# A change to a kernel

A Trainium2 kernel in raw Bass. Each change is traced through the code before it is run; then its result is given, and at the end why.

## The inputs

From the reference program:

~~~python
kernel_name = 'mk_conv_preact_d2_conv_nchw32_b2112d'
_drawn_inputs = setup_inputs
def setup_inputs(seed: int = 0):
    np.random.seed(seed)
    _w = jnp.asarray
    def _rec_inputs():
        import jax
        import jax.numpy as jnp
        _gk = jax.random.key(seed)
        x = -4.117e-05 + 1 * jax.random.normal(jax.random.fold_in(_gk, 1), (8, 32, 512, 512), jnp.float32)
        return x
    x = _rec_inputs()
    def _L0_conv_setup():
        import jax, jax.numpy as jnp
        import numpy as np
        KSIZE = 5
        SIGMA = 1.0
        def _gauss_kernel1d(k: int, sigma: float) -> jnp.ndarray:
            half = (k - 1) * 0.5
            xs = np.linspace(-half, half, k)
            pdf = np.exp(-0.5 * (xs / sigma) ** 2)
            return jnp.asarray(pdf / pdf.sum(), dtype=jnp.float32)
        key = jax.random.key(seed)
        x = jax.random.normal(key, (16, 32, 512, 512), dtype=jnp.float32)
        return {'x': x}
    _L0_conv_all = _L0_conv_setup()
    _L0_conv_in = {k: v for k, v in _L0_conv_all.items() if k in ()}
    del _L0_conv_all
    def _L1_conv_setup():
        import jax, jax.numpy as jnp
        import numpy as np
        NUM_BITS = 8
        QMIN = -2.0 ** (NUM_BITS - 1) + 1.0
        QMAX = 2.0 ** (NUM_BITS - 1) - 1.0
        RUN_MIN, RUN_MAX = (-1.0, 1.0)
        KERNEL, STRIDE, PAD = (3, 1, 1)
        _scale_in = max(max(abs(RUN_MAX), abs(RUN_MIN)) / QMAX, 1e-08)
        INPUT_SCALE = float(2.0 ** np.round(np.log2(_scale_in)))
        def _ste_quant(x, scale):
            xs = x / scale
            return xs + jax.lax.stop_gradient(jnp.round(jnp.clip(xs, QMIN, QMAX)) - xs)
        def _weight_scale(w):
            s = jnp.maximum(jnp.maximum(jnp.abs(jnp.max(w)), jnp.abs(jnp.min(w))) / QMAX, 1e-08)
            return 2.0 ** jnp.round(jnp.log2(s))
        def _adder2d(qx, qw):
            N = qx.shape[0]
            Cout = qw.shape[0]
            patches = jax.lax.conv_general_dilated_patches(qx, (KERNEL, KERNEL), (STRIDE, STRIDE), [(PAD, PAD), (PAD, PAD)])
            _, K, Ho, Wo = patches.shape
            pr = patches.reshape(N, K, Ho * Wo)
            wf = qw.reshape(Cout, K)
            def per_out(wk):
                return -jnp.sum(jnp.abs(pr - wk[None, :, None]), axis=1)
            out = jax.lax.map(jax.checkpoint(per_out), wf)
            return jnp.transpose(out, (1, 0, 2)).reshape(N, Cout, Ho, Wo)
        key = jax.random.key(seed)
        kx, kw = jax.random.split(key)
        x = jax.random.normal(kx, (16, 32, 128, 128), dtype=jnp.float32)
        weight = jax.random.normal(kw, (32, 32, 3, 3), dtype=jnp.float32)
        return {'x': x, 'weight': weight}
    _L1_conv_all = _L1_conv_setup()
    _L1_conv_in = {k: v for k, v in _L1_conv_all.items() if k in ('weight', )}
    del _L1_conv_all
    return {
        "x": x,
        "L1_conv_weight": _L1_conv_in["weight"],
    }
def setup_inputs(seed=0):
    import zlib
    import numpy as np
    out = dict(_drawn_inputs(seed))
    spreads = {}
    factors = {'L1_conv_weight': 2.744}
    for name, (base, spread) in spreads.items():
        noise = np.random.default_rng([zlib.crc32(name.encode()), seed]).standard_normal(out[name].shape)
        drawn = base * np.exp(spread * noise) if base else spread * noise
        out[name] = jnp.asarray(drawn.astype(out[name].dtype))
    for name, factor in factors.items():
        out[name] = (out[name] * factor).astype(out[name].dtype)
    return out
~~~

## The kernel

This version passes the check below. Parts that the changes do not touch are left out, as marked.

~~~python
import concourse.bass as bass
from concourse import mybir
from contextlib import ExitStack
import numpy as np
F32 = mybir.dt.float32
BF16 = mybir.dt.bfloat16
I32 = mybir.dt.int32
I16 = mybir.dt.int16
ALU = mybir.AluOpType
ACT = mybir.ActivationFunctionType
AX = mybir.AxisListType.X
P = 128
N_IMG, C, H, W = 8, 32, 512, 512
BANDS = 4
GROUP_C = 2
TILES = GROUP_C * BANDS
N_GROUPS = N_IMG * C // GROUP_C
XP = W + 4
QP = W + 2
GROUP_N = TILES * W
ROWS = 16
CHUNKS = P // ROWS
N_CHUNKS = N_IMG * CHUNKS
FU = 4
UNITS = C // FU
TAPS = 9
PER_UNIT = FU * TAPS
HALF = UNITS * PER_UNIT // 2
FEAT = ROWS * QP
XT = (ROWS + 2) * QP
QUAD = 4
SETS = 2
RPB = ROWS // QUAD // SETS
UNIT_COLS = RPB * W
MAKERS = (
    "DDDADDDADDDDADDDDADDDADDDADDDADDDDAD",
    "DDADDADDDDADDDDADDDADDDADDDADDDADDDA",
    "DDDDADDDADDADDDADDADDDADDDADDDADDDAD",
    "DDADDDADDDDADDDADDDADDDADDDADDDDDADD",
    "ADDDADDDDADDDADDDADDDDADDDADDDADDDDA",
    "DDDADDADDDDADDDADDDDADDDADDDADDDADDD",
    "ADDDADDDADDDADDDADADDDDADDDADDDADDDD",
    "ADDADDDADDDDADDDADDDADDDADDDADDDDDAD",
)
ORDER = "".join(MAKERS)
N_D, N_A = ORDER.count("D"), ORDER.count("A")
D_SLOTS, A_SLOTS = 4, 2
AHEAD = C // GROUP_C + 2
EPS = 1e-5
Q_SCALE = 128.0
QMAX = 127.0
MAGIC = 1.5 * 2.0 ** 23
BLUR_BANKS = 3
S_HI, S_LO = 2 * UNITS, 0
def blur_taps():
    at = np.linspace(-2.0, 2.0, 5)
    pdf = np.exp(-0.5 * at ** 2)
    return (pdf / pdf.sum()).astype(np.float32)
def slot_of(who, slots):
    total = ORDER.count(who)
    table = []
    for n in range(total):
        slot = n % slots
        if n >= slots:
            before = n - slots
        else:
            before = max(m for m in range(total) if m % slots == slot) - total
        table.append((slot, before + 1))
    return table
def shape_constants():
    k = blur_taps().astype(np.float64)
    own = np.zeros((3, P, P))
    for kind in range(3):
        for out in range(P):
            for d in range(-2, 3):
# ... lines 76 to 84 left out
                own[kind, row, out] += k[d + 2]
    blur = np.stack([own * k[s] for s in range(3)]).transpose(2, 0, 1, 3).reshape(P, 9 * P)
    halo = np.zeros((2, 5, 2, P))
    for s in range(5):
        for r in range(2):
            for out in range(P):
                above, below = (r - 2) - out, P + r - out
                if -2 <= above <= 2:
                    halo[0, s, r, out] = k[above + 2] * k[s]
                if -2 <= below <= 2:
                    halo[1, s, r, out] = k[below + 2] * k[s]
    halo_m = np.zeros((P, P))
    halo_m[:20] = halo.reshape(20, P)
    ident = np.eye(P)
    mean = np.full((P, P), 1.0 / P)
    mean_sq = np.full((P, P), 1.0 / P / 1.0)
    sel = np.zeros((BANDS, C, SETS, FU + 1, SETS, FU, BANDS))
    for b in range(BANDS):
        for s in range(SETS):
            for f in range(FU):
                sel[b, :, s, f, s, f, b] = -2.0 / Q_SCALE
            sel[b, :, s, FU, s, :, b] = -1.0 / Q_SCALE
    band_sum = np.zeros((BANDS, C, QUAD, SETS, FU, BANDS))
    for b in range(BANDS):
        band_sum[b, :, :, :, :, b] = 1.0
    pick = np.zeros((QUAD, SETS, FU, BANDS, FU))
    for f in range(FU):
        pick[:, :, f, :, f] = 1.0 / Q_SCALE
    sign = np.zeros((P, UNITS, FU, TAPS))
    for u in range(UNITS):
        for tap in range(TAPS):
# ... lines 116 to 119 left out
SEL_COLS = SETS * (FU + 1) * 32
KEPT_COLS = 9 * P + 4 * P
SETUP_COLS = P + SEL_COLS + FU + C * TAPS
CONST_COLS = KEPT_COLS + SETUP_COLS
def build(nc, x, weight, consts, out):
    taps = blur_taps().astype(np.float64)
    blur_sum = float(taps.sum() ** 2)
    x1_dram = nc.dram_tensor("x1_scratch", (N_IMG, C, H, W), F32, kind="Internal").ap()
    q_dram = nc.dram_tensor("q_scratch", (N_IMG * C, H + 2, QP), BF16, kind="Internal").ap()
# ... lines 129 to 134 left out
    with ctx:
        def sb(name, shape, dt):
            return ctx.enter_context(nc.sbuf_tensor(name, shape, dt))
        def sem(name):
            return ctx.enter_context(nc.semaphore(name))
        xt = sb("xt", [P, 2 * XT], BF16)
        feat_d = sb("feat_d", [P, D_SLOTS, FEAT], BF16)
        feat_a = sb("feat_a", [P, A_SLOTS, FEAT], BF16)
        res = sb("res", [P, 2, UNIT_COLS], F32)
        s_hi = sb("s_hi", [P, UNIT_COLS], BF16)
        s_lo = sb("s_lo", [P, UNIT_COLS], BF16)
        qw = sb("qw", [P, C * TAPS], F32)
        neg_qw = sb("neg_qw", [P, C * TAPS], F32)
        sel = sb("sel", [P, SETS * (FU + 1), 32], BF16)
        ident_bf = sb("ident_bf", [P, P], BF16)
        bias = sb("bias", [P, UNITS], F32)
        xin = sb("xin", [P, 2, TILES, XP], F32)
        halo = sb("halo", [20, BANDS, W], F32)
        q_int = sb("q_int", [P, TILES, XP], I16)
        kept = sb("kept", [P, KEPT_COLS], F32)
        centre = sb("centre", [P, 3, P], F32)
        x_stats = sb("x_stats", [P, 2], F32)
        x1_stats = sb("x1_stats", [P, 2], F32)
        stats6 = sb("stats6", [P, TILES, 6], F32)
        stats6_x1 = sb("stats6_x1", [P, TILES, 6], F32)
        moment = sb("moment", [P, 5], F32)
        neg_half = sb("neg_half", [P, 1], F32)
        spread = sb("spread", [P, 4], F32)
        coef1 = sb("coef1", [P, 2, 3], F32)
        coef2 = sb("coef2", [P, 2], F32)
        small = sb("small", [P, 8], F32)
        q_out = q_int[:, :, :].bitcast(BF16)
        q_rows = q_out[:, :, 1:1 + QP]
        blur_m = kept[:, 0:9 * P].rearrange("p (s k m) -> p s k m", s=3, k=3)
# ... lines 169 to 182 left out
        sums = ctx.enter_context(nc.psum_tensor("sums", [P, 2, UNIT_COLS], F32))
        blurred = ctx.enter_context(nc.psum_tensor("blurred", [P, BLUR_BANKS, W], F32))
        scal = ctx.enter_context(nc.psum_tensor("scal", [P, W], F32))
# ... lines 186 to 191 left out
        x_loaded, reflected, halo_loaded = sem("x_loaded"), sem("reflected"), sem("halo_loaded")
        x_seen, x1_seen, act_step = sem("x_seen"), sem("x1_seen"), sem("act_step")
        sum1, sum2, copied1, copied2 = sem("sum1"), sem("sum2"), sem("copied1"), sem("copied2")
        spread1, spread2, coefs1_ready, coefs2_ready = sem("spread1"), sem("spread2"), sem("coefs1_ready"), sem("coefs2_ready")
        pool_step, centre_ready = sem("pool_step"), sem("centre_ready")
        tile_blurred, x1_ready, x1_stored = sem("tile_blurred"), sem("x1_ready"), sem("x1_stored")
        q_int_ready, q_ready, q_stored = sem("q_int_ready"), sem("q_ready"), sem("q_stored")
        kept_loaded, setup_loaded, w_loaded = sem("kept_loaded"), sem("setup_loaded"), sem("w_loaded")
        border_clear, border_stored = sem("border_clear"), sem("border_stored")
        passed = sem("passed")
        setup_v, setup_t, neg_ready = sem("setup_v"), sem("setup_t"), sem("neg_ready")
        block = ctx.enter_context(nc.Block())
        FINISH_AT = 1
        EVICT_AT = 6
        S_STEPS = (106, 110, 114, 118, 122, 126, 130, 134, 138)
        S_HI_STEP = 8
        S_TAKE_STEP = 10
        S_LO_STEP = 13
        MEAN_STEPS = (90, 98, 113, 121)
        COPY_STEPS = (96, 103, 119, 126)
        CENTRE_STEP = 133
        BLUR_STEPS = (1, 3, 5, 7, 9, 11, 13, 15, 17, 19, 21, 23, 25, 27, 29, 31, 34, 36, 38, 40, 42, 44, 46, 48, 50, 52, 54, 56, 58, 60,
            62, 64, 67, 69, 71, 73, 75, 77, 79, 81, 83, 85, 87, 89, 91, 93, 95, 98)
        X1_STEPS = (17, 29, 42, 55, 67, 80, 93, 106)
        QUANTISE_STEP = 136
        CLIP_STEP = 141
        FIRST_MEANS = (26, 30, 4, 7)
        X_STATS_STEPS = (78, 81, 84, 87)
        X1_STATS_STEPS = (40, 64, 88, 109)
        D_TABLE, A_TABLE = slot_of("D", D_SLOTS), slot_of("A", A_SLOTS)
        PREP_CHUNKS = (N_GROUPS - AHEAD) // 2
        def wait_counted(engine, semaphore, count):
            engine.wait_ge(semaphore, count)
            engine.sem_inc(passed, 1)
        @block.sync
        def _(sync):
            def load_x(g, p):
                sync.dma_start(xin[:, p, :, 2:2 + W], x_tiles[:, bass.ds(g * TILES, TILES), :]).then_inc(x_loaded, 16)
            def load_halo(p, ch):
                t = ch * BANDS
                for s in range(5):
                    sync.dma_start(halo[2 * s:2 * s + 2, 1:4, :], xin[P - 2:P, p, t:t + 3, s:s + W]).then_inc(halo_loaded, 16)
                    sync.dma_start(halo[10 + 2 * s:12 + 2 * s, 0:3, :], xin[0:2, p, t + 1:t + 4, s:s + W]).then_inc(halo_loaded, 16)
            def halo_first(g, p, blurred_before):
                wait_counted(sync, reflected, 4 * g + 4)
                if blurred_before is not None:
                    wait_counted(sync, tile_blurred, blurred_before)
                load_halo(p, 0)
            def halo_second(g, p):
                wait_counted(sync, tile_blurred, 8 * g + 4)
                load_halo(p, 1)
            def store_x1(g, p):
                wait_counted(sync, x1_ready, 8 * g + 8)
                sync.dma_start(x1_tiles_v[:, bass.ds(g * TILES, TILES), :], xin[:, p, :, 2:2 + W]).then_inc(x1_stored, 16)
            def next_x(g, p, following):
                wait_counted(sync, q_int_ready, g + 1)
                wait_counted(sync, x1_stored, 16 * g + 16)
                load_x(following, p)
            def store_q(g):
                wait_counted(sync, q_ready, g + 1)
                for ch in range(GROUP_C):
                    sync.dma_start(q_dram[bass.ds(g * GROUP_C + ch, 1), 1:1 + H, :].rearrange("c (b k) w -> k (c b) w", k=P),
                                   q_rows[:, ch * BANDS:(ch + 1) * BANDS, :]).then_inc(q_stored, 16)
            def load_chunk(k):
                img, part, slot = k // CHUNKS, k % CHUNKS, k % 2
                for b in range(BANDS):
                    sync.dma_start(xt[C * b:C * b + C, bass.ds(slot * XT, XT)],
                                   q_flat[bass.ds(img * C, C), bass.ds(part * FEAT + b * P * QP, XT)]).then_inc(xt_loaded, 16)
            def unit_rows(rows, k, u, j, s):
                return rows[bass.ds((k // CHUNKS) * (C * BANDS) + u * (FU * BANDS), FU * BANDS),
                            bass.ds((k % CHUNKS) * (ROWS * W) + (SETS * j + s) * UNIT_COLS, UNIT_COLS)]
            def unit_part(u, j, s):
                at = 32 * j + FU * BANDS * s
                return res[at:at + FU * BANDS, u % 2, :]
            def load_res(k, u):
                for j in range(QUAD):
                    for s in range(SETS):
                        sync.dma_start(unit_part(u, j, s), unit_rows(x1_rows, k, u, j, s)).then_inc(res_loaded[u % 2], 16)
            def store_unit(k, u):
                wait_counted(sync, sums_free, UNITS * k + (u + 3))
                for j in range(QUAD):
                    for s in range(SETS):
                        sync.dma_start(unit_rows(out_rows, k, u, j, s), unit_part(u, j, s)).then_inc(out_stored[u % 2], 16)
                wait_counted(sync, out_stored[u % 2], (UNITS // 2 * k + (u // 2 + 1)) * (16 * QUAD * SETS))
# ... lines 276 to 293 left out
            sync.wait_ge(border_stored, 16 * N_IMG)
            sync.wait_ge(q_stored, 32 * (C // GROUP_C))
            load_chunk(0)
            store_x1(AHEAD - 1, (AHEAD - 1) % 2)
# ... lines 298 to 300 left out
            store_q(AHEAD - 1)
            def iteration(k, half, prep, last):
                g = 2 * k + half + AHEAD
                for v in range(UNITS // 2):
                    u = half * (UNITS // 2) + v
                    if prep and v == 1:
                        halo_second(g, half)
                    if prep and v == 3:
                        halo_first(g + 1, 1 - half, 8 * g + 8)
                        store_x1(g, half)
                        next_x(g, half, (g + 2) % N_GROUPS)
                        store_q(g)
                    store_unit(k, u)
                    if u + 2 < UNITS:
                        load_res(k, u + 2)
                    elif not last:
                        load_res(k + 1, u + 2 - UNITS)
            def chunks(first, end, prep, last):
                with sync.Fori(first, end) as k:
                    if not last:
                        if prep:
                            wait_counted(sync, q_stored, 32 * (2 * k + AHEAD))
                        else:
                            sync.wait_ge(q_stored, 32 * N_GROUPS)
                        wait_counted(sync, xt_loaded, 64 * k + 64)
                        load_chunk(k + 1)
                    for half in range(2):
                        iteration(k, half, prep, last)
            chunks(0, PREP_CHUNKS, True, False)
            chunks(PREP_CHUNKS, N_CHUNKS - 1, False, False)
            chunks(N_CHUNKS - 1, N_CHUNKS, False, True)
            sync.wait_ge(x_loaded, 16 * (N_GROUPS + 2))
            sync.wait_ge(halo_loaded, 320 * N_GROUPS + 160)
        @block.gpsimd
        def _(pool):
            def reflect(g, p):
                wait_counted(pool, x_loaded, 16 * g + 16)
                for dst, src in ((0, 4), (1, 3), (W + 2, W), (W + 3, W - 1)):
                    nc.gpsimd.tensor_copy(xin[:, p, :, dst:dst + 1], xin[:, p, :, src:src + 1]).then_inc(reflected, 1)
            def chain(base, instructions, done):
                for n, make in enumerate(instructions):
                    if n:
                        wait_counted(pool, pool_step, base + n)
                    ins = make()
                    if n < len(instructions) - 1:
                        ins.then_inc(pool_step, 1)
                    else:
                        ins.then_inc(done, 1)
            def two(o, a, b, op):
                return lambda: nc.gpsimd.tensor_tensor(o, a, b, op)
            def spread_of(stats, mean, d, square):
                return [two(d, stats[:, 0:1], mean, ALU.add), two(square, d, d, ALU.mult)]
            spread_x = spread_of(x_stats, moment[:, 0:1], spread[:, 0:1], spread[:, 1:2])
            spread_x1 = spread_of(x1_stats, moment[:, 3:4], spread[:, 2:3], spread[:, 3:4])
            def coefs_x(p):
                scale, shift, std = coef1[:, p, 0:1], coef1[:, p, 1:2], coef1[:, p, 2:3]
                return [two(scale, moment[:, 1:2], neg_half[:, :], ALU.pow), two(shift, moment[:, 2:3], scale, ALU.mult),
                        two(std, moment[:, 1:2], scale, ALU.mult)]
            scale2, shift2 = coef2[:, 0:1], coef2[:, 1:2]
            coefs_x1 = [two(scale2, moment[:, 4:5], neg_half[:, :], ALU.pow), two(shift2, moment[:, 3:4], scale2, ALU.mult)]
            def first_coefs(g, p, at):
                reflect(g, p)
                wait_counted(pool, x_seen, g + 1)
                wait_counted(pool, copied1, 2 * g + 1)
                chain(at, spread_x, spread1)
                wait_counted(pool, copied1, 2 * g + 2)
                chain(at + 1, coefs_x(p), coefs1_ready)
            def second_coefs(g, at):
                wait_counted(pool, x1_seen, g + 1)
                wait_counted(pool, copied2, 2 * g + 1)
                chain(at, spread_x1, spread2)
                wait_counted(pool, copied2, 2 * g + 2)
                chain(at + 1, coefs_x1, coefs2_ready)
            pool.wait_ge(kept_loaded, 16)
# ... lines 375 to 379 left out
                    second_coefs(g, 5 * g + 6)
        @block.scalar
        def _(act):
            junk = q_out[:, :, 2:2 + W]
            def x1_tile(g, p, i):
                if i == 0:
                    act.wait_ge(coefs1_ready, g + 1)
                act.wait_ge(tile_blurred, 8 * g + i + 1)
                nc.scalar.activation(xin[:, p, i, 2:2 + W], blurred[:, (i + 2) % BLUR_BANKS, :], ACT.Identity,
                                     bias=coef1[:, p, 1:2], scale=coef1[:, p, 0:1]).then_inc(x1_ready, 1)
            def quantise(g, p):
                act.wait_ge(coefs2_ready, g + 1)
                if not (isinstance(g, int) and g == 0):
                    act.wait_ge(q_stored, 32 * g)
                nc.scalar.activation(q_int[:, :, 2:2 + W], xin[:, p, :, 2:2 + W], ACT.Identity,
                                     bias=coef2[:, 1:2], scale=coef2[:, 0:1]).then_inc(q_int_ready, 1)
            def evict_unit(unit, u):
                act.wait_ge(unit_done, unit + 1)
                nc.scalar.activation(res[:, u % 2, :], sums[:, u % 2, :], ACT.Identity, bias=bias[:, u:u + 1]).then_inc(sums_free, 1)
            def keep_s_hi(k):
                act.wait_ge(s_summed, k + 1)
                nc.scalar.activation(s_hi[:, :], blurred[:, 0:2, :].rearrange("p a w -> p (a w)"), ACT.Identity, scale=-1.0).then_inc(s_hi_ready, 1)
            def keep_s_lo(k):
                act.wait_ge(s_rest, k + 1)
                nc.scalar.activation(s_lo[:, :], blurred[:, 0:2, :].rearrange("p a w -> p (a w)"), ACT.Identity, scale=-1.0).then_inc(s_lo_ready, 1)
            act.sem_inc(sums_free, 2)
            act.wait_ge(border_stored, 16 * N_IMG)
            for g in range(AHEAD):
                if g:
                    quantise(g - 1, (g - 1) % 2)
                for i in range(3):
                    x1_tile(g, g % 2, i)
                for i in range(3, TILES):
                    x1_tile(g, g % 2, i)
            quantise(AHEAD - 1, (AHEAD - 1) % 2)
            act.wait_ge(neg_ready, 1)
            def prep_step(g, p, step):
                if step in X1_STEPS:
                    x1_tile(g, p, X1_STEPS.index(step))
                if step == QUANTISE_STEP:
                    quantise(g, p)
            def iteration(k, prep):
                source = act.snap((k % 2) * XT)
                made = act.snap(k * N_A)
                a = 0
                for i, who in enumerate(ORDER):
                    u, at = i // PER_UNIT, i % PER_UNIT
                    tap, f = at // FU, at % FU
                    half, step = i // HALF, i % HALF
                    if who == "A":
                        slot, used = A_TABLE[a]
                        wait_counted(act, feat_a_free, made + (used + A_SLOTS))
                        nc.scalar.activation(feat_a[:, slot, :], xt[:, bass.ds(source + (tap // 3) * QP, FEAT)], ACT.Relu,
                                             bias=neg_qw[:, (u * FU + f) * TAPS + tap:(u * FU + f) * TAPS + tap + 1]).then_inc(feat_a_ready, 1)
                        a += 1
                    if at == EVICT_AT:
                        if u:
                            evict_unit(UNITS * k + (u - 1), u - 1)
                        elif prep:
                            with act.If(k):
                                evict_unit(UNITS * k - 1, UNITS - 1)
                        else:
                            evict_unit(UNITS * k - 1, UNITS - 1)
                    if half == 0 and step == S_HI_STEP:
                        keep_s_hi(k)
                    if half == 0 and step == S_LO_STEP:
                        keep_s_lo(k)
                    if prep:
                        prep_step(2 * k + half + AHEAD, half, step)
            def chunks(first, end, prep):
                with act.Fori(first, end) as k:
                    act.wait_ge(xt_loaded, 64 * k + 64)
                    iteration(k, prep)
            chunks(0, PREP_CHUNKS, True)
# ... lines 454 to 456 left out
        def _(dve):
# ... lines 458 to 461 left out
            n = [0]
            def chained(ins):
                n[0] += 1
                ins.then_inc(setup_v, 1)
                dve.wait_ge(setup_v, n[0])
            dve.wait_ge(w_loaded, 16 * BANDS)
            dve.wait_ge(kept_loaded, 16)
            dve.wait_ge(setup_loaded, 16)
            chained(nc.vector.tensor_copy(ident_bf[:, :], ident))
            chained(nc.vector.tensor_copy(sel[:, :, :].rearrange("p f m -> p (f m)"), sel_f32))
# ... lines 472 to 475 left out
            n[0] += 1
            dve.wait_ge(setup_t, 1)
            chained(nc.vector.tensor_reduce(wrow[:, 0:1], scal[0:1, 0:P], AX, ALU.max))
            chained(nc.vector.tensor_scalar(wrow[:, 0:1], wrow[:, 0:1], float(np.float32(1.0 / QMAX)), 1e-8, ALU.mult, ALU.max))
# ... lines 480 to 482 left out
            n[0] += 1
            dve.wait_ge(setup_t, 2)
            chained(nc.vector.tensor_copy(small[:, 3:4], scal[:, P:P + 1]))
            chained(nc.vector.tensor_scalar(qw[:, :], qw[:, :], small[:, 3:4], QMAX, ALU.mult, ALU.min))
            chained(nc.vector.tensor_scalar(qw[:, :], qw[:, :], -QMAX, MAGIC, ALU.max, ALU.add))
            chained(nc.vector.tensor_scalar(qw[:, :], qw[:, :], MAGIC, None, ALU.subtract))
            nc.vector.tensor_scalar(neg_qw[:, :], qw[:, :], -1.0, None, ALU.mult).then_inc(neg_ready, 1)
            chained(nc.vector.tensor_tensor(signed, qw[:, :], sign, ALU.mult))
            nc.vector.tensor_reduce(wsum, signed.rearrange("p (f t) -> p f t", t=TAPS), AX, ALU.add).then_inc(setup_v, 1)
            n[0] += 1
            dve.wait_ge(setup_t, 3)
            chained(nc.vector.tensor_tensor(picked, scal[:, 2 * P:2 * P + C].rearrange("p (a f) -> p a f", f=FU),
                                            pick.rearrange("p (a f) -> p a f", a=1).broadcast_to([P, UNITS, FU]), ALU.mult))
            chained(nc.vector.tensor_reduce(bias[:, :], picked, AX, ALU.add))
            def see_tiles(g, p, part, of, first, last, seen):
                for i in range(first, last):
                    ins = nc.vector.bn_stats(part[:, i, :], xin[:, p, i, 2:2 + W])
                if last == TILES:
                    ins.then_inc(act_step, 1)
                    wait_counted(dve, act_step, 2 * g + 3 if seen is x1_seen else 1 if isinstance(g, int) and g == 0 else 2 * g)
                    nc.vector.bn_aggr(of[:, :], part[:, :, :].rearrange("p t s -> p (t s)")).then_inc(seen, 1)
            def x_tiles_seen(g, p, quarter):
                if quarter == 0:
                    dve.wait_ge(x_loaded, 16 * g + 16)
                see_tiles(g, p, stats6, x_stats, 2 * quarter, 2 * quarter + 2, x_seen)
            def x1_tiles_seen(g, p, quarter):
                dve.wait_ge(x1_ready, 8 * g + 2 * quarter + 2)
                see_tiles(g, p, stats6_x1, x1_stats, 2 * quarter, 2 * quarter + 2, x1_seen)
            def copy_sum(g, n):
                dve.wait_ge(sum1 if n < 2 else sum2, 2 * g + n % 2 + 1)
                if n == 0:
                    nc.vector.tensor_scalar(moment[:, 2:3], scal[:, 0:1], -blur_sum, None, ALU.mult)
                    nc.vector.tensor_scalar(moment[:, 0:1], scal[:, 0:1], -1.0, None, ALU.mult).then_inc(copied1, 1)
                elif n == 1:
                    nc.vector.tensor_scalar(moment[:, 1:2], scal[:, 1:2], EPS, None, ALU.add).then_inc(copied1, 1)
                elif n == 2:
                    nc.vector.tensor_scalar(moment[:, 3:4], scal[:, 2:3], -1.0, None, ALU.mult).then_inc(copied2, 1)
                else:
                    nc.vector.tensor_scalar(moment[:, 4:5], scal[:, 3:4], EPS, Q_SCALE ** -2, ALU.add, ALU.mult).then_inc(copied2, 1)
            def make_centre(g, p):
                dve.wait_ge(coefs1_ready, g + 1)
                if not (isinstance(g, int) and g == 0):
                    dve.wait_ge(tile_blurred, 8 * g)
                nc.vector.scalar_tensor_tensor(out=centre[:, :, :], in0=ident.rearrange("p (a m) -> p a m", a=1).broadcast_to([P, 3, P]),
                                               scalar=coef1[:, p, 2:3], in1=blur_m[:, 2, :, :], op0=ALU.mult, op1=ALU.add).then_inc(centre_ready, 1)
            def clip_q(g):
                dve.wait_ge(q_int_ready, g + 1)
                nc.vector.tensor_scalar(q_out[:, :, 2:2 + W], q_int[:, :, 2:2 + W], -QMAX, QMAX, ALU.max, ALU.min).then_inc(q_ready, 1)
            for quarter in range(4):
                x_tiles_seen(0, 0, quarter)
            copy_sum(0, 0)
            copy_sum(0, 1)
            make_centre(0, 0)
            for g in range(AHEAD):
                if g:
                    x1_tiles_seen(g - 1, (g - 1) % 2, 3)
                    copy_sum(g - 1, 2)
                    copy_sum(g - 1, 3)
                    clip_q(g - 1)
                for quarter in range(2):
                    x1_tiles_seen(g, g % 2, quarter)
                for quarter in range(4):
                    x_tiles_seen(g + 1, (g + 1) % 2, quarter)
                copy_sum(g + 1, 0)
                copy_sum(g + 1, 1)
                x1_tiles_seen(g, g % 2, 2)
                make_centre(g + 1, (g + 1) % 2)
            x1_tiles_seen(AHEAD - 1, (AHEAD - 1) % 2, 3)
            copy_sum(AHEAD - 1, 2)
            copy_sum(AHEAD - 1, 3)
            clip_q(AHEAD - 1)
            def prep_step(g, p, step):
                if step in X_STATS_STEPS:
                    x_tiles_seen(g + 1, 1 - p, X_STATS_STEPS.index(step))
                if step in X1_STATS_STEPS:
                    x1_tiles_seen(g, p, X1_STATS_STEPS.index(step))
                if step in COPY_STEPS:
                    which = COPY_STEPS.index(step)
                    copy_sum(g + 1 if which < 2 else g, which)
                if step == CENTRE_STEP:
                    make_centre(g + 1, 1 - p)
                if step == CLIP_STEP:
                    clip_q(g)
            def iteration(k, prep):
                source = dve.snap((k % 2) * XT)
                made = dve.snap(k * N_D)
                d = 0
                for i, who in enumerate(ORDER):
                    u, at = i // PER_UNIT, i % PER_UNIT
                    tap, f = at // FU, at % FU
                    half, step = i // HALF, i % HALF
                    if who == "D":
                        slot, used = D_TABLE[d]
                        dve.wait_ge(feat_d_free, made + (used + D_SLOTS))
                        nc.vector.tensor_scalar(feat_d[:, slot, :], xt[:, bass.ds(source + (tap // 3) * QP, FEAT)],
                                                qw[:, (u * FU + f) * TAPS + tap:(u * FU + f) * TAPS + tap + 1], None, ALU.max).then_inc(feat_d_ready, 1)
                        d += 1
                    if prep:
                        prep_step(2 * k + half + AHEAD, half, step)
            def chunks(first, end, prep):
                with dve.Fori(first, end) as k:
                    dve.wait_ge(xt_loaded, 64 * k + 64)
                    iteration(k, prep)
            chunks(0, PREP_CHUNKS, True)
            chunks(PREP_CHUNKS, N_CHUNKS, False)
        @block.tensor
        def _(pe):
# ... lines 590 to 592 left out
            pe.wait_ge(setup_v, 6)
            nc.tensor.matmul(scal[0:1, 0:P], small[:, 2:3], ident, start=True, stop=True).then_inc(setup_t, 1)
            pe.wait_ge(setup_v, 11)
            nc.tensor.matmul(scal[:, P:P + 1], ones_row, wrow[:, 2:3], start=True, stop=True).then_inc(setup_t, 1)
            pe.wait_ge(setup_v, 17)
            nc.tensor.matmul(scal[:, 2 * P:2 * P + C], band_sum, wsum, start=True, stop=True).then_inc(setup_t, 1)
            pe.wait_ge(setup_v, 19)
            def group_mean(g, n):
                seen, spread_ready, summed = (x_seen, spread1, sum1) if n < 2 else (x1_seen, spread2, sum2)
                stats = x_stats if n < 2 else x1_stats
                if n % 2 == 0:
                    pe.wait_ge(seen, g + 1)
                    nc.tensor.matmul(scal[:, n:n + 1], mean_m, stats[:, 0:1], start=True, stop=True).then_inc(summed, 1)
                else:
                    pe.wait_ge(spread_ready, g + 1)
                    nc.tensor.matmul(scal[:, n:n + 1], mean_m, spread[:, n:n + 1], start=True, stop=False)
                    nc.tensor.matmul(scal[:, n:n + 1], mean_sq_m, stats[:, 1:2], start=False, stop=True).then_inc(summed, 1)
            def blur_piece(g, p, n, after_s=None):
                i, s = n // 6, n % 6
                band = i % BANDS
                kind = 0 if band == 0 else 2 if band == BANDS - 1 else 1
                dst = blurred[:, (i + 2) % BLUR_BANKS, :]
                if n == 0:
                    pe.wait_ge(centre_ready, g + 1)
                    pe.wait_ge(reflected, 4 * g + 4)
                if s == 0 and i >= BLUR_BANKS:
                    pe.wait_ge(x1_ready, 8 * g + (i - 2))
                elif s == 0 and i < 2 and not (isinstance(g, int) and g == 0):
                    pe.wait_ge(x1_ready, 8 * g + (i - 1))
                if s == 0 and i == 1 and after_s is not None:
                    pe.wait_ge(s_lo_ready, after_s + 1)
# ... lines 624 to 630 left out
            def sum_s(slot, tap, done):
                for s in range(SETS):
                    for r in range(RPB):
                        for j in range(QUAD):
                            at = slot * XT + ((SETS * j + s) * RPB + r + tap // 3) * QP + tap % 3
                            ins = nc.tensor.matmul(blurred[32 * j:32 * j + 32, r, :], sel[:, s * (FU + 1) + FU, :], xt[:, at:at + W],
                                                   start=(tap == 0 and s == 0), stop=(tap == TAPS - 1 and s == SETS - 1))
                if done:
                    ins.then_inc(s_summed, 1)
            def take_s_hi(k):
                pe.wait_ge(s_hi_ready, k + 1)
                for r in range(RPB):
                    ins = nc.tensor.matmul(blurred[:, r, :], ident_bf[:, :], s_hi[:, r * W:(r + 1) * W], start=False, stop=True,
                                           skip_group_check=True)
                ins.then_inc(s_rest, 1)
            for n in range(2):
                group_mean(0, n)
# ... lines 648 to 656 left out
            pe.wait_ge(xt_loaded, 64)
            pe.wait_ge(x1_ready, 8 * AHEAD)
            for tap in range(TAPS):
                sum_s(0, tap, tap == TAPS - 1)
            def sum_feature(u, tap, f, slot, feat, free):
                kw = tap % 3
                for s in range(SETS):
                    for r in range(RPB):
                        for j in range(QUAD):
                            at = ((SETS * j + s) * RPB + r) * QP + kw
                            ins = nc.tensor.matmul(sums[32 * j:32 * j + 32, u % 2, r * W:(r + 1) * W], sel[:, s * (FU + 1) + f, :], feat[:, slot, at:at + W],
                                                   start=(tap == 0 and f == 0 and s == 0), stop=False)
                ins.then_inc(free, 1)
            def finish_unit(unit, k, u):
                pe.wait_ge(s_lo_ready, k + 1)
                pe.wait_ge(res_loaded[u % 2], (UNITS // 2 * k + (u // 2 + 1)) * (16 * QUAD * SETS))
                for r in range(RPB):
                    dst = sums[:, u % 2, r * W:(r + 1) * W]
                    nc.tensor.matmul(dst, ident_bf[:, :], s_hi[:, r * W:(r + 1) * W], start=False, stop=False)
                    nc.tensor.matmul(dst, ident_bf[:, :], s_lo[:, r * W:(r + 1) * W], start=False, stop=False)
                for r in range(RPB):
                    ins = nc.tensor.matmul(sums[:, u % 2, r * W:(r + 1) * W], ident, res[:, u % 2, r * W:(r + 1) * W], start=False, stop=True)
                ins.then_inc(unit_done, 1)
            def prep_step(k, g, p, step):
                if step in BLUR_STEPS:
                    for n, at in enumerate(BLUR_STEPS):
                        if at == step:
                            blur_piece(g, p, n, k if p == 0 else None)
                if step in MEAN_STEPS:
                    which = MEAN_STEPS.index(step)
                    group_mean(g + 1 if which < 2 else g, which)
            def iteration(k, prep, last):
                parity = pe.snap(k % 2)
                d_made, a_made = pe.snap(k * N_D), pe.snap(k * N_A)
                d = a = 0
                for i, who in enumerate(ORDER):
                    u, at = i // PER_UNIT, i % PER_UNIT
                    tap, f = at // FU, at % FU
                    half, step = i // HALF, i % HALF
                    g = 2 * k + half + AHEAD
                    if at == 0:
                        pe.wait_ge(sums_free, UNITS * k + (u + 1))
                    if who == "D":
                        pe.wait_ge(feat_d_ready, d_made + (d + 1))
                        sum_feature(u, tap, f, D_TABLE[d][0], feat_d, feat_d_free)
                        d += 1
                    else:
                        pe.wait_ge(feat_a_ready, a_made + (a + 1))
                        sum_feature(u, tap, f, A_TABLE[a][0], feat_a, feat_a_free)
                        a += 1
                    if at == FINISH_AT:
                        if u:
                            finish_unit(UNITS * k + (u - 1), k, u - 1)
                        elif prep:
                            with pe.If(k):
                                finish_unit(UNITS * k - 1, k - 1, UNITS - 1)
                        else:
                            finish_unit(UNITS * k - 1, k - 1, UNITS - 1)
                    if half == 0 and step == S_TAKE_STEP:
                        take_s_hi(k)
                    if half == 1 and not last and step in S_STEPS:
                        at_tap = S_STEPS.index(step)
                        if at_tap == 0:
                            pe.wait_ge(xt_loaded, 64 * k + 128)
                            pe.wait_ge(x1_ready, 8 * g + 8 if prep else 8 * N_GROUPS)
                        with pe.If(parity):
                            sum_s(0, at_tap, at_tap == TAPS - 1)
                        with pe.If(1 - parity):
                            sum_s(1, at_tap, at_tap == TAPS - 1)
                    if prep:
                        prep_step(k, g, half, step)
            def chunks(first, end, prep, last):
                with pe.Fori(first, end) as k:
                    pe.wait_ge(xt_loaded, 64 * k + 64)
                    iteration(k, prep, last)
# ... lines 732 to 735 left out
def kernel(x, L1_conv_weight):
    import concourse.bacc as bacc
    from concourse.bass_utils import run_bass_kernel_spmd
    nc = bacc.Bacc("TRN2", target_bir_lowering=False, num_devices=1)
    arrays = {"x": np.ascontiguousarray(x), "weight": np.ascontiguousarray(L1_conv_weight), "consts": shape_constants()}
    args = [nc.dram_tensor(n, a.shape, mybir.dt.from_np(a.dtype), kind="ExternalInput").ap() for n, a in arrays.items()]
    out = nc.dram_tensor("out", (N_IMG, C, H, W), F32, kind="ExternalOutput").ap()
    build(nc, *args, out)
    return run_bass_kernel_spmd(nc, [arrays], core_ids=[0]).results[0]["out"]
~~~

## The check

Each version is built for the chip and then run in the instruction-level simulator with its race detector on. The run must end, and the outputs must be finite and agree with the reference within bounds. A version can fail by a data race, a semaphore race, a deadlock, NaN or inf, wrong values, a read of memory that it has not written, or a refusal by the build. The simulator fills memory that was never written with NaN and refuses most reads of bytes that still belong to an earlier tile.

## Change 1, to the kernel above

~~~diff
--- before.py
+++ after.py
@@ -34,13 +34,13 @@
 UNIT_COLS = RPB * W
 MAKERS = (
     "DDDADDDADDDDADDDDADDDADDDADDDADDDDAD",
-    "DDADDADDDDADDDDADDDADDDADDDADDDADDDA",
-    "DDDDADDDADDADDDADDADDDADDDADDDADDDAD",
-    "DDADDDADDDDADDDADDDADDDADDDADDDDDADD",
-    "ADDDADDDDADDDADDDADDDDADDDADDDADDDDA",
-    "DDDADDADDDDADDDADDDDADDDADDDADDDADDD",
-    "ADDDADDDADDDADDDADADDDDADDDADDDADDDD",
-    "ADDADDDADDDDADDDADDDADDDADDDADDDDDAD",
+    "DDADDDADDDDADDDADDDADDDDADDDADDDADDD",
+    "DDADDDDDDADDDADDDADDDADDDDADDDADDDAD",
+    "DDDDADDDDADDDADDDADDDADDDADDDDDADDDA",
+    "DDDADDDADDDDADDDADDDADDDADDDADDDDADD",
+    "DADDDADDDDADDDADDDADDDDADDDADDDADDDD",
+    "DADDDDDDADDDADDDADDDADDDDADDDADDDADD",
+    "DDADDDDDADDDADDDADDDADDDDADDADDDDDAD",
 )
 ORDER = "".join(MAKERS)
 N_D, N_A = ORDER.count("D"), ORDER.count("A")
@@ -97,7 +97,7 @@
     halo_m[:20] = halo.reshape(20, P)
     ident = np.eye(P)
     mean = np.full((P, P), 1.0 / P)
-    mean_sq = np.full((P, P), 1.0 / P / 1.0)
+    mean_sq = np.full((P, P), 1.0 / P / GROUP_N)
     sel = np.zeros((BANDS, C, SETS, FU + 1, SETS, FU, BANDS))
     for b in range(BANDS):
         for s in range(SETS):
@@ -155,8 +155,8 @@
         centre = sb("centre", [P, 3, P], F32)
         x_stats = sb("x_stats", [P, 2], F32)
         x1_stats = sb("x1_stats", [P, 2], F32)
-        stats6 = sb("stats6", [P, TILES, 6], F32)
-        stats6_x1 = sb("stats6_x1", [P, TILES, 6], F32)
+        x1_part = sb("x1_part", [P, TILES], F32)
+        x1_junk = sb("x1_junk", [P, TILES], F32)
         moment = sb("moment", [P, 5], F32)
         neg_half = sb("neg_half", [P, 1], F32)
         spread = sb("spread", [P, 4], F32)
@@ -207,8 +207,8 @@
         S_HI_STEP = 8
         S_TAKE_STEP = 10
         S_LO_STEP = 13
-        MEAN_STEPS = (90, 98, 113, 121)
-        COPY_STEPS = (96, 103, 119, 126)
+        MEAN_STEPS = (79, 86, 114, 121)
+        COPY_STEPS = (85, 91, 119, 126)
         CENTRE_STEP = 133
         BLUR_STEPS = (1, 3, 5, 7, 9, 11, 13, 15, 17, 19, 21, 23, 25, 27, 29, 31, 34, 36, 38, 40, 42, 44, 46, 48, 50, 52, 54, 56, 58, 60,
             62, 64, 67, 69, 71, 73, 75, 77, 79, 81, 83, 85, 87, 89, 91, 93, 95, 98)
@@ -216,8 +216,9 @@
         QUANTISE_STEP = 136
         CLIP_STEP = 141
         FIRST_MEANS = (26, 30, 4, 7)
-        X_STATS_STEPS = (78, 81, 84, 87)
-        X1_STATS_STEPS = (40, 64, 88, 109)
+        X_SUM_STEP = 70
+        X_SQUARE_STEP = 76
+        X1_SQUARE_STEP = 110
         D_TABLE, A_TABLE = slot_of("D", D_SLOTS), slot_of("A", A_SLOTS)
         PREP_CHUNKS = (N_GROUPS - AHEAD) // 2
         def wait_counted(engine, semaphore, count):
@@ -349,7 +350,7 @@
             def two(o, a, b, op):
                 return lambda: nc.gpsimd.tensor_tensor(o, a, b, op)
             def spread_of(stats, mean, d, square):
-                return [two(d, stats[:, 0:1], mean, ALU.add), two(square, d, d, ALU.mult)]
+                return [two(d, stats[:, 0:1], mean, ALU.subtract), two(square, d, d, ALU.mult)]
             spread_x = spread_of(x_stats, moment[:, 0:1], spread[:, 0:1], spread[:, 1:2])
             spread_x1 = spread_of(x1_stats, moment[:, 3:4], spread[:, 2:3], spread[:, 3:4])
             def coefs_x(p):
@@ -386,11 +387,28 @@
                     act.wait_ge(coefs1_ready, g + 1)
                 act.wait_ge(tile_blurred, 8 * g + i + 1)
                 nc.scalar.activation(xin[:, p, i, 2:2 + W], blurred[:, (i + 2) % BLUR_BANKS, :], ACT.Identity,
-                                     bias=coef1[:, p, 1:2], scale=coef1[:, p, 0:1]).then_inc(x1_ready, 1)
+                                     bias=coef1[:, p, 1:2], scale=coef1[:, p, 0:1], accum_out=x1_part[:, i:i + 1]).then_inc(x1_ready, 1)
+            def x_sum(g, p):
+                act.wait_ge(x_loaded, 16 * g + 16)
+                if not (isinstance(g, int) and g < 2):
+                    act.wait_ge(q_stored, 32 * (g - 1))
+                nc.scalar.activation(junk, xin[:, p, :, 2:2 + W], ACT.Identity, scale=-1.0 / GROUP_N,
+                                     accum_out=x_stats[:, 0:1]).then_inc(act_step, 1)
+            def x_square(g, p):
+                act.wait_ge(act_step, 1 if isinstance(g, int) and g == 0 else 2 * g)
+                nc.scalar.activation(junk, xin[:, p, :, 2:2 + W], ACT.Square, bias=x_stats[:, 0:1],
+                                     accum_out=x_stats[:, 1:2]).then_inc(x_seen, 1)
+            def x1_square(g, p):
+                act.wait_ge(x1_ready, 8 * g + 8)
+                nc.scalar.activation(x1_junk[:, :], x1_part[:, :], ACT.Identity, scale=-1.0 / GROUP_N,
+                                     accum_out=x1_stats[:, 0:1]).then_inc(act_step, 1)
+                act.wait_ge(act_step, 2 * g + 3)
+                if not (isinstance(g, int) and g == 0):
+                    act.wait_ge(q_stored, 32 * g)
+                nc.scalar.activation(junk, xin[:, p, :, 2:2 + W], ACT.Square, bias=x1_stats[:, 0:1],
+                                     accum_out=x1_stats[:, 1:2]).then_inc(x1_seen, 1)
             def quantise(g, p):
                 act.wait_ge(coefs2_ready, g + 1)
-                if not (isinstance(g, int) and g == 0):
-                    act.wait_ge(q_stored, 32 * g)
                 nc.scalar.activation(q_int[:, :, 2:2 + W], xin[:, p, :, 2:2 + W], ACT.Identity,
                                      bias=coef2[:, 1:2], scale=coef2[:, 0:1]).then_inc(q_int_ready, 1)
             def evict_unit(unit, u):
@@ -404,18 +422,30 @@
                 nc.scalar.activation(s_lo[:, :], blurred[:, 0:2, :].rearrange("p a w -> p (a w)"), ACT.Identity, scale=-1.0).then_inc(s_lo_ready, 1)
             act.sem_inc(sums_free, 2)
             act.wait_ge(border_stored, 16 * N_IMG)
+            x_sum(0, 0)
+            x_square(0, 0)
             for g in range(AHEAD):
                 if g:
+                    x1_square(g - 1, (g - 1) % 2)
                     quantise(g - 1, (g - 1) % 2)
                 for i in range(3):
                     x1_tile(g, g % 2, i)
+                x_sum(g + 1, (g + 1) % 2)
+                x_square(g + 1, (g + 1) % 2)
                 for i in range(3, TILES):
                     x1_tile(g, g % 2, i)
+            x1_square(AHEAD - 1, (AHEAD - 1) % 2)
             quantise(AHEAD - 1, (AHEAD - 1) % 2)
             act.wait_ge(neg_ready, 1)
             def prep_step(g, p, step):
                 if step in X1_STEPS:
                     x1_tile(g, p, X1_STEPS.index(step))
+                if step == X_SUM_STEP:
+                    x_sum(g + 1, 1 - p)
+                if step == X_SQUARE_STEP:
+                    x_square(g + 1, 1 - p)
+                if step == X1_SQUARE_STEP:
+                    x1_square(g, p)
                 if step == QUANTISE_STEP:
                     quantise(g, p)
             def iteration(k, prep):
@@ -494,29 +524,15 @@
             chained(nc.vector.tensor_tensor(picked, scal[:, 2 * P:2 * P + C].rearrange("p (a f) -> p a f", f=FU),
                                             pick.rearrange("p (a f) -> p a f", a=1).broadcast_to([P, UNITS, FU]), ALU.mult))
             chained(nc.vector.tensor_reduce(bias[:, :], picked, AX, ALU.add))
-            def see_tiles(g, p, part, of, first, last, seen):
-                for i in range(first, last):
-                    ins = nc.vector.bn_stats(part[:, i, :], xin[:, p, i, 2:2 + W])
-                if last == TILES:
-                    ins.then_inc(act_step, 1)
-                    wait_counted(dve, act_step, 2 * g + 3 if seen is x1_seen else 1 if isinstance(g, int) and g == 0 else 2 * g)
-                    nc.vector.bn_aggr(of[:, :], part[:, :, :].rearrange("p t s -> p (t s)")).then_inc(seen, 1)
-            def x_tiles_seen(g, p, quarter):
-                if quarter == 0:
-                    dve.wait_ge(x_loaded, 16 * g + 16)
-                see_tiles(g, p, stats6, x_stats, 2 * quarter, 2 * quarter + 2, x_seen)
-            def x1_tiles_seen(g, p, quarter):
-                dve.wait_ge(x1_ready, 8 * g + 2 * quarter + 2)
-                see_tiles(g, p, stats6_x1, x1_stats, 2 * quarter, 2 * quarter + 2, x1_seen)
             def copy_sum(g, n):
                 dve.wait_ge(sum1 if n < 2 else sum2, 2 * g + n % 2 + 1)
                 if n == 0:
-                    nc.vector.tensor_scalar(moment[:, 2:3], scal[:, 0:1], -blur_sum, None, ALU.mult)
-                    nc.vector.tensor_scalar(moment[:, 0:1], scal[:, 0:1], -1.0, None, ALU.mult).then_inc(copied1, 1)
+                    nc.vector.tensor_scalar(moment[:, 2:3], scal[:, 0:1], blur_sum, None, ALU.mult)
+                    nc.vector.tensor_copy(moment[:, 0:1], scal[:, 0:1]).then_inc(copied1, 1)
                 elif n == 1:
                     nc.vector.tensor_scalar(moment[:, 1:2], scal[:, 1:2], EPS, None, ALU.add).then_inc(copied1, 1)
                 elif n == 2:
-                    nc.vector.tensor_scalar(moment[:, 3:4], scal[:, 2:3], -1.0, None, ALU.mult).then_inc(copied2, 1)
+                    nc.vector.tensor_copy(moment[:, 3:4], scal[:, 2:3]).then_inc(copied2, 1)
                 else:
                     nc.vector.tensor_scalar(moment[:, 4:5], scal[:, 3:4], EPS, Q_SCALE ** -2, ALU.add, ALU.mult).then_inc(copied2, 1)
             def make_centre(g, p):
@@ -528,34 +544,21 @@
             def clip_q(g):
                 dve.wait_ge(q_int_ready, g + 1)
                 nc.vector.tensor_scalar(q_out[:, :, 2:2 + W], q_int[:, :, 2:2 + W], -QMAX, QMAX, ALU.max, ALU.min).then_inc(q_ready, 1)
-            for quarter in range(4):
-                x_tiles_seen(0, 0, quarter)
             copy_sum(0, 0)
             copy_sum(0, 1)
             make_centre(0, 0)
             for g in range(AHEAD):
                 if g:
-                    x1_tiles_seen(g - 1, (g - 1) % 2, 3)
                     copy_sum(g - 1, 2)
                     copy_sum(g - 1, 3)
                     clip_q(g - 1)
-                for quarter in range(2):
-                    x1_tiles_seen(g, g % 2, quarter)
-                for quarter in range(4):
-                    x_tiles_seen(g + 1, (g + 1) % 2, quarter)
                 copy_sum(g + 1, 0)
                 copy_sum(g + 1, 1)
-                x1_tiles_seen(g, g % 2, 2)
                 make_centre(g + 1, (g + 1) % 2)
-            x1_tiles_seen(AHEAD - 1, (AHEAD - 1) % 2, 3)
             copy_sum(AHEAD - 1, 2)
             copy_sum(AHEAD - 1, 3)
             clip_q(AHEAD - 1)
             def prep_step(g, p, step):
-                if step in X_STATS_STEPS:
-                    x_tiles_seen(g + 1, 1 - p, X_STATS_STEPS.index(step))
-                if step in X1_STATS_STEPS:
-                    x1_tiles_seen(g, p, X1_STATS_STEPS.index(step))
                 if step in COPY_STEPS:
                     which = COPY_STEPS.index(step)
                     copy_sum(g + 1 if which < 2 else g, which)
~~~

### Trace

1. Diff in order.
 - `MAKERS`: maker pattern, so `ORDER`, `N_D`, `N_A`, slot tables.
 - `mean_sq`: divided by `GROUP_N`.
 - `stats6`, `stats6_x1` removed; `x1_part`, `x1_junk` [P, 8] F32 added.
 - `MEAN_STEPS`, `COPY_STEPS` moved; `X_SUM_STEP` 70, `X_SQUARE_STEP` 76, `X1_SQUARE_STEP` 110 replace the DVE statistic steps.
 - `spread_of`: add becomes subtract.
 - ACT: `accum_out` on `x1_tile`; new `x_sum`, `x_square`, `x1_square`; `quantise` loses its `q_stored` wait; warm-up and `prep_step` calls added.
 - DVE: `see_tiles` and its callers removed; `copy_sum` signs changed.

2. Maker pattern. Row 1 splits into runs 3+4+5+4+4+5+4+4+3 = 36, and row 3 also adds up to 36; the other new rows have the same form. `slot_of` derives from `ORDER`: for n = 0 it takes the last n of that slot minus the total, so the wrap between chunks stays right for any `N_A`, odd or even. All three engines use the same tables. Closed.

3. Arithmetic. `x_sum` gives -m_p with scale -1/4096, and `GROUP_N` = 8*512 = 4096 elements per partition. `x_square` sums (x - m_p)^2. PE column 0 becomes -m; `moment[:, 0:1]` is a plain copy, so d = -m_p - (-m), whose square is the wanted one. Column 1 is mean(d^2) + sum/(128*4096), the variance. `moment[:, 2:3]` = -m*blur_sum, as before. For x1, `x1_part` holds eight tile sums, scaled by -1/4096; `moment[:, 3:4]` = -m1, so `shift2` keeps its sign. All values agree with the old path.

4. `act_step` counts. ACT order: x_sum(0)→1, wait 1. x_sum(1)→2, wait 2*1. x1_square(0)→3, wait 3. x_sum(2)→4, wait 4. x1_square(1)→5, wait 5. At the first prep half, g = 18: x_sum(19) is the 20th sum after 18 x1 squares, giving 38 = 2*19; then x1_square(18) gives 39 = 2*18+3. One engine increments and waits, and each bias read follows completion of its writer. Closed.

5. Can `x_stats` be overwritten while read? Readers for g are Pool's spread, PE's two means and ACT's own x_square. x_sum(g+1) follows `x1_tile(g, ., 0)`, which waits `coefs1_ready` g+1, issued after `copied1` 2g+2, hence after `sum1` 2g+2. `x1_stats` is guarded likewise: quantise(g-1) waits `coefs2_ready` g before x1_square(g). `x1_part` is written by eight x1_tiles, and x1_square waits `x1_ready` 8g+8; the next x1_tile follows quantise, which depends on that reduction. Closed.

6. Does `junk` trample live q data? It aliases `q_int` columns 2..513; the border columns 1 and 514 of `q_rows` are not touched. x_sum(g+1) waits `q_stored` 32*g, which means both stores of groups 0..g-1. x_sum(1) waits nothing, but no quantise has run and `border_stored` was awaited. x1_square(g) waits 32*g too, so the wait moved out of quantise still stands before it. quantise(g) follows x1_square(g) through x1_seen, PE, Pool and coefs2. Between x_square(g+1) and x1_square(g) both write `junk`; ACT is strict FIFO by the Trainium skill's TensorE page, and five x1_tiles (warm-up) with their awaited completions lie between. Nothing reads these bytes. Closed on that ordering.

7. `xin` reuse. `next_x(g)` waits `q_int_ready` g+1, and quantise(g) depends on x1_square(g) having finished. x_square(g) finishes before coefs1 lets x1_tile write in place. Closed.

8. Deadlock in the prep loop. ACT makes x_square at step 76, PE needs it at 79. DVE copies at 85, PE needs spread1 at 86, DVE copies again at 91. ACT squares x1 at 110, after its own last tile at 106; PE 114, DVE 119, PE 121, DVE 126, ACT quantise 136, DVE 141. Each engine consumes or makes the current feature before its prep step, so every awaited step is earlier on its engine. x_sum at 70 needs `q_stored` of the previous half, issued by Sync at v == 3 there, ahead of the later `store_unit`. Closed.

9. Warm-up deadlock. x_sum(g+1) follows tiles 0..2 and needs store_q(g-1). The Sync warm-up order is left out. `halo_second(g)` needs tile 3 blurred, which of `x1_ready` needs only 8g+1, so it likely does not trap Sync. Loading group g+1 follows quantise(g-1), also earlier on ACT. No printed cycle.

10. Which waits went with the removed DVE blocks? `x1_seen` formerly came from DVE after copy n = 1; it now comes from ACT. Bank `scal` holds all four columns. In the prep loop PE's write of column 2 at 114 follows D features made after copy step 91, so it is ordered. Column 0 at step 79 follows features after the previous copy 126. In warm-up, piece 0 of g+1 waits `centre_ready` g+2, made after copy_sum(g+1, 1); column 0 at the next mean waits x_seen, which follows quantise(g) and thus `copied2` 2g+2.

11. At the end of warm-up, is PE's mean(17, 2) ordered after DVE's copy_sum(18, 1)? That PE loop is left out. If the mean follows the last blur piece, no printed semaphore orders the two accesses, which use different columns of one bank. The bytes are disjoint, and if `FIRST_MEANS` 30 counts blur pieces, pieces 31..47, the last three x1_tiles and two ACT reductions stand between them, so an overlap in time is remote. The Trainium skill's PSUM page makes a simultaneous access in one bank and quadrant an error; this remains the only open point.

12. Legality. ACT reads and writes SBUF here with [P, 1] bias operands and accumulator outputs, which the skill's ScalarE page allows. DVE `tensor_copy` from `scal` is a PSUM read with one tensor input. Space shrinks. First reads of `x1_part` and both statistics columns follow their writes.

13. The statistics are consistent and every reuse is guarded. The riskiest new access is the `junk` write of x_sum(g+1), closed by `act.wait_ge(q_stored, 32 * (g - 1))`. The remaining risk is the bank order at the end of warm-up in step 11. The forecast is a pass.

Verdict before the run: it passes the check (chance of passing: 84 in 100).

### Result

The version failed with a data race.

~~~text
PsumBankConflict: PSUM bank conflict (core 0): PE WRITE(scal) and the earlier DVE READ(scal) both use PSUM bank 7, partitions 0-31, and nothing orders them: the earlier instruction is DVE instruction #150 and engine PE is only synchronized with DVE instructions through #149.
Prior Instruction I-4318 : DVE TensorScalarPtr wait:S[sum1]>=38 out=[dt.float32@moment_set+1:[[5, 128], [1, 1]]] in=[dt.float32@scal_set+1:[[512, 128], [1, 1]], 0.00001] op0=AluOpType.add reverse0=False op1=AluOpType.bypass reverse1=False apply_transpose=False is_tensor_scalar_addr=False is_scalar_tensor_tensor=False is_tensor_tensor_scan=False negate_second_output=False  update:S[copied1]++1
Current Instruction I-7501 :  PE Matmult wait:S[x1_seen]>=18 out=[dt.float32@scal_set+2:[[512, 128], [1, 1]]] in=[dt.float32@x1_stats_set:[[2, 128], [1, 1]], dt.float32@kept_set+1408:[[1664, 128], [1, 128]]] start_tensor_calc=True stop_tensor_calc=True tile_size=(128, 128) tile_position=(0, 0)  update:S[sum2]++1
~~~

## Trying a fix

Step 11's open point is the fault: the PE write into `scal` waiting `x1_seen` >= 18 is `group_mean(17, 2)`, and the DVE read waiting `sum1` >= 38 is `copy_sum(18, 1)`. PE must also wait for that read's `copied1`, 2g + 4 = 38; `centre_ready` comes too late at step 133.

~~~diff
--- before.py
+++ after.py
@@ -606,4 +606,6 @@
                 if n % 2 == 0:
                     pe.wait_ge(seen, g + 1)
+                    if n == 2:
+                        pe.wait_ge(copied1, 2 * g + 4)
                     nc.tensor.matmul(scal[:, n:n + 1], mean_m, stats[:, 0:1], start=True, stop=True).then_inc(summed, 1)
                 else:
~~~

`copied1` at 2g + 4 is raised by `copy_sum(g + 1, 1)` itself, so every column 2 write follows that read. In the prep loop DVE reaches it at step 91, before PE's 114, and the next increment needs a later PE mean, so no deadlock or uncounted increment is apparent. Column 0 is ordered through ACT's quantise; columns 1 and 3 through Pool. The left-out warm-up order and a race in the later loops are the remaining risks. Chance of passing: 88 in 100.

The patched version passed the check.

The pass confirms that the wait on `copied1` orders the reported pair, without a reported deadlock or second fault; the patched version was not run on a chip. It is a cure, since PE now waits for the DVE read itself. It gives up only the overlap of `group_mean(17, 2)` with that read: in the prep loop the D features already carry the order. The remark on the warm-up order rests on left-out lines.

## Why change 1 failed

The deciding rule, from the message and the PSUM page that step 11 cites, is bank and partitions, not columns. In the passing kernel `x1_seen` came from DVE: `bn_aggr` in `x1_tiles_seen(AHEAD - 1, (AHEAD - 1) % 2, 3)` stands after `copy_sum(g + 1, 1)` on the DVE queue, so PE's wait covered the copy. The change lets ACT raise it in `x1_square`, and nothing that ACT waits for there needs `copied1` 38. PE's own `group_mean(18, 1)` waits `spread1` 19, which needs only `copied1` 37; that is the copy just before the read, the message's "through #149".

The page makes an actual overlap a `PSUM_COLLISION` on the chip, with wrong data. Much work normally separates the two accesses, so whether a chip would hit it is unclear (not run).

The trace in hindsight. Step 11 found the exact pair, "is PE's mean(17, 2) ordered after DVE's copy_sum(18, 1)?", and saw that no printed semaphore orders it if the mean follows the last blur piece. It then set this aside with "an overlap in time is remote". The check asks for an order, not for a likely overlap, so the intervening pieces, tiles and reductions settle nothing. The printed chain shows the gap: `x1_square` waits `x1_ready`, `act_step` and `q_stored`, and `x1_tile(17, ...)` waits `coefs1_ready` 18 and `tile_blurred`; none of these needs the copy that raises `copied1` to 38. Step 13's "every reuse is guarded" is therefore false for the bank of `scal`, and it should have forecast a failure by a data race.

Step 10 noted that `x1_seen` formerly came from DVE after copy n = 1, but did not conclude that at the end of the warm-up this wait had carried the order. Its last number stands if the next mean after piece 0 of g+1 is that of group g+2: in the warm-up `x_square(g + 2, ...)` follows `quantise(g, ...)`, so `x_seen` implies `copied2` 2g+2. The patched version passed with no added wait for column 0.

To carry over. When the increment of a semaphore moves to another engine, list every earlier access of the old engine that the wait used to cover, and find another ordering path for each that conflicts with what the waiter does next, through the same bytes or through the same PSUM bank and 32-partition quadrant, at the end of a warm-up too. A long gap in time is not such a path.
